# A change to a kernel

A Trainium2 kernel in raw Bass. Each change is traced through the code before it is run; then its result is given, and at the end why.

## The inputs

From the reference program:

~~~python
kernel_name = 'mk_metaformer_d4_conv_nchw256_r4_406051'
~~~

The reference program's inputs, by name, type and shape:

~~~text
x: float32 [8, 64, 16, 16]
L0_conv_Wq: float32 [64, 64]
L0_conv_bq: float32 [64]
L0_conv_Wk: float32 [64, 64]
L0_conv_bk: float32 [64]
L0_conv_Wv: float32 [128, 64]
L0_conv_bv: float32 [128]
L0_conv_Wf: float32 [64, 64]
L0_conv_bf: float32 [64]
L0_conv_bn_gamma: float32 [64]
L0_conv_bn_beta: float32 [64]
L0_conv_bn_mean: float32 [64]
L0_conv_bn_var: float32 [64]
L0_ffn_router_w: float32 [8, 64]
L0_ffn_w1: float32 [8, 64, 64]
L0_ffn_b1: float32 [8, 64]
L0_ffn_w2: float32 [8, 64, 64]
L0_ffn_b2: float32 [8, 64]
L1_conv_qkv_w: float32 [192, 64]
L1_conv_qkv_b: float32 [192]
L1_conv_fc_w: float32 [4, 4]
L1_conv_fc_b: float32 [4]
L1_conv_ln_g: float32 [16]
L1_conv_ln_b: float32 [16]
L1_conv_proj_w: float32 [64, 64]
L1_conv_proj_b: float32 [64]
L1_ffn_gate_w: float32 [64, 16]
L1_ffn_gate_b: float32 [16]
L1_ffn_w1: float32 [16, 64, 128]
L1_ffn_w2: float32 [16, 64, 128]
L1_ffn_w3: float32 [16, 128, 64]
L2_conv_phi_w: float32 [24, 256]
L2_conv_phi_b: float32 [24]
L2_conv_rms_w: float32 [256]
L2_conv_alpha_pre: float32 [1]
L2_conv_alpha_post: float32 [1]
L2_conv_alpha_res: float32 [1]
L2_conv_conv_w: float32 [64, 64, 3, 3]
L2_conv_conv_b: float32 [64]
L2_ffn_router_w: float32 [8, 64]
L2_ffn_w1: float32 [8, 64, 64]
L2_ffn_b1: float32 [8, 64]
L2_ffn_w2: float32 [8, 64, 64]
L2_ffn_b2: float32 [8, 64]
L3_conv_codebook: float32 [256, 64]
L3_ffn_gate_w: float32 [64, 8]
L3_ffn_gate_b: float32 [8]
L3_ffn_W1: float32 [8, 64, 128]
L3_ffn_b1: float32 [8, 128]
L3_ffn_W2: float32 [8, 128, 64]
L3_ffn_b2: float32 [8, 64]
~~~

## The kernel

This version passes the check below. Parts that the changes do not touch are left out, as marked.

~~~python
import concourse.bass as bass
from concourse import mybir
from contextlib import ExitStack
B, C, H, W = 8, 64, 16, 16
P = 128
NT = B * H * W // P
HALF = NT // 2
NPIX = H * W
DILS = (1, 2, 4, 8)
PADX = 8
CODES = 256
EPS_C, EPS_T = 1e-6, 1e-5
MOE = [dict(E=8, D2=64, act="gelu", skip=True, norm=True, swiglu=False),
       dict(E=16, D2=128, act="silu", skip=False, norm=True, swiglu=True),
       dict(E=8, D2=64, act="gelu", skip=True, norm=True, swiglu=False),
       dict(E=8, D2=128, act="gelu", skip=False, norm=False, swiglu=False)]
PACKS = {
    "c0": [("wqkv", P, 256), ("xT", P, NT * C), ("bqkv", P, 256), ("ident", P, P), ("headmask", P, 128),
           ("headmean", P, P), ("blockmask", P, 16)],
    "c1": [("xR", P, NT * C), ("wf", P, 64), ("bf", P, 64), ("bng", P, 64), ("bnb", P, 64),
           ("bnm", P, 64), ("bnv", P, 64)],
    "r": [("rw0", P, 8), ("rw1", P, 16), ("rw2", P, 8), ("rw3", P, 8), ("gb1", P, 16), ("gb3", P, 8),
# ... lines 23 to 33 left out
STAGED = ("m0", "m1", "m2", "m3")
WSCALE = 64.0
CSCALE = 16.0
SPLIT = [("c0", "wqkv"), ("r", "rw0"), ("m0", "w1_0"), ("m0", "w2_0"), ("l1", "qkvw"), ("r", "rw1"), ("m1", "w1_1"),
         ("m1", "wu_1"), ("m1", "w2_1"), ("l2", "convw"), ("r", "rw2"), ("m2", "w1_2"), ("m2", "w2_2"), ("l2", "cbT"),
         ("r", "rw3"), ("m3", "w1_3"), ("m3", "w2_3")]
HALF_PACK = [("identh", P, P), ("rowshift", P, 3 * P), ("sel0", 16, 4 * P), ("sel1", 32, 16 * P), ("sel3", 16, 8 * P)]
def pack_columns(spec):
    at, where = 0, {}
    for name, rows, cols in spec:
        where[name] = (at, rows, cols)
        at += cols
    return where, at
def metaformer(nc: bass.Bass, dram, codebook, out):
    fp32, fp16, i32, u32 = mybir.dt.float32, mybir.dt.float16, mybir.dt.int32, mybir.dt.uint32
    ALU = mybir.AluOpType
    ACT = mybir.ActivationFunctionType
    AX = mybir.AxisListType.X
    ctx = ExitStack()
    with ctx:
        def sb(name, shape, dt=fp32):
            return ctx.enter_context(nc.sbuf_tensor(name, shape, dt))
        def sem(name):
            return ctx.enter_context(nc.semaphore(name))
        packs, K = {}, {}
        kvx_mem = sb("kvx_mem", [P, 3 * (NT + 2 * PADX) * 2 * C])
# ... lines 60 to 73 left out
        WH, WL = {}, {}
# ... lines 75 to 78 left out
        res = sb("res", [P, NT, C])
# ... lines 80 to 90 left out
        big = sb("big", [P, 2 * 2304])
# ... lines 92 to 107 left out
        q1 = sb("q1", [P, NT, C])
        kvx = kvx_mem[:, :].rearrange("p (r x a c) -> p r x a c", r=3, a=2, c=C)
# ... lines 110 to 117 left out
        fx = sb("fx", [P, NT, C])
# ... lines 119 to 139 left out
        rp = sb("rp", [P, NT, 16])
        rk = sb("rk", [P, NT, 16])
        o1 = sb("o1", [P, NT, 16])
        o2 = sb("o2", [P, NT, 16])
        rm = [sb(f"rm{i}", [P, NT]) for i in range(6)]
        c2 = sb("c2", [P, NT, 32], fp16)
        cT = sb("cT", [32, NT * P], fp16)
        b2s = sb("b2s", [16, 2, 64], fp16)
        b2f = sb("b2f", [16, 64])
        DEPTH, LAG = 4, 3
        g = sb("g", [P, DEPTH, 512])
        u = big[:, 0:DEPTH * 512].rearrange("p (a c) -> p a c", a=DEPTH)
        gw = big[:, DEPTH * 512:2 * DEPTH * 512].rearrange("p (a c) -> p a c", a=DEPTH)
        gh, gl = (a[:, :, :].rearrange("p t c -> p (t c)").bitcast(fp16).rearrange("p (a c) -> p a c", a=DEPTH)
                  for a in (q1, fx))
        bank = [ctx.enter_context(nc.psum_tensor(f"bank{i}", [P, 512], fp32)) for i in range(8)]
        loaded = {pk: sem("loaded_" + pk) for pk in packs}
        S = {n: sem(n) for n in (
            "vec_step src_ready high_ready low_ready halves_T chan_act chan_vec wsplit_high wsplit "
            "consts_set qkv_out qkv_in sq_ready qk_normed q_T q_chan kv_out kv_sq "
            "kvn_out heads_ready gate_out gmax_ready gexp_ready gated wf_in wf_out "
            "logits_out sub_ready exp_ready comb_ready comb_T comb_act comb_vec b2_ready "
            "h_out act_out branch_in cb_out weighted unit_high unit_low_vec unit_low_pool second_out acc_in "
            "pool_step guess_ready rstd_ready kv1_out kv1_in shift_out shift_in att_sub att_exp stk_ready mix_set mix_out pb_out pbias_in "
# ... lines 164 to 167 left out
        chunks = 4
        SPL = ["ln0", "ln1", "ln2", "stk", "fln", "ln3", "ln4", "ln5", "ln6", "ln7"]
        TRN = [x for x in SPL if x != "ln4"]
        units = [m["E"] * m["D2"] // P for m in MOE]
        first_unit = [chunks * sum(units[:m]) for m in range(4)]
        def tiles(h, i, k):
            return slice(2 * i + h, 2 * (i + k) + h - 1, 2)
        def low_on_pool(m, k):
            return MOE[m]["swiglu"] or k % 2 == 1
        def lows(m, k, pool):
            before = sum(low_on_pool(a, b) == pool for a in range(m) for b in range(chunks * units[a]))
            return before + sum(low_on_pool(m, b) == pool for b in range(k + 1))
        AFTER_MOE = ("ln2", "ln4", "ln6")
        def chunk_before(m, k, steps):
            c, left = divmod(k - LAG - steps, units[m])
            return c - 1 if left == 0 and 1 <= c < chunks and m < 3 else None
        @block.sync
        def _(sp):
            for pk in ("c0", "r", "m1", "l2", "m3"):
                sp.dma_start(packs[pk], dram[pk]).then_inc(loaded[pk], 16)
            for c in range(chunks):
                sp.wait_ge(S["acc_in"], 3 * chunks + c + 1)
                t = slice(4 * c, 4 * c + 4)
                sp.dma_start(out[:, t, :], res[:, t, :]).then_inc(S["stored"], 16)
            sp.wait_ge(S["stored"], 16 * chunks)
        @block.gpsimd
        def _(pool):
            nc.gpsimd.memset(ones[:, :], 1.0).then_inc(S["consts_set"], 1)
            nc.gpsimd.memset(zrow[:, :], 0.0).then_inc(S["consts_set"], 1)
            for n, (pk, name) in enumerate(SPLIT):
                pool.wait_ge(loaded[pk], 16)
                nc.gpsimd.tensor_scalar(K[name], K[name], WSCALE, 1.0, ALU.mult, ALU.mult)\
                    .then_inc(S["wsplit_high"], 1)
                pool.wait_ge(S["wsplit_high"], 2 * n + 1)
                nc.gpsimd.tensor_copy(WH[name], K[name]).then_inc(S["wsplit_high"], 1)
                pool.wait_ge(S["wsplit_high"], 2 * n + 2)
                nc.gpsimd.tensor_tensor(WL[name], K[name], WH[name], ALU.subtract).then_inc(S["wsplit"], 1)
            pool.wait_ge(S["wsplit"], len(SPLIT))
            pool.wait_ge(S["kv_out"], 1)
            pool.wait_ge(S["halves_T"], 4)
            nc.gpsimd.memset(kvx_mem[:, :], 0.0).then_inc(S["pads_set"], 1)
            steps = [0]
            def pseq(ins):
                steps[0] += 1
                ins.then_inc(S["pool_step"], 1)
                pool.wait_ge(S["pool_step"], steps[0])
            def newton(m, c):
                t = slice(4 * c, 4 * c + 4)
                y, x, w = rstd[:, t], veps[:, t], newt[:, t]
                pool.wait_ge(S["guess_ready"], 3 * m + c + 1)
                for i in range(3):
                    pseq(nc.gpsimd.tensor_tensor(w, y, y, ALU.mult))
                    pseq(nc.gpsimd.tensor_tensor(w, w, x, ALU.mult))
                    pseq(nc.gpsimd.tensor_scalar(w, w, -0.5, 1.5, ALU.mult, ALU.add))
                    last = nc.gpsimd.tensor_tensor(y, y, w, ALU.mult)
                    if i < 2:
                        pseq(last)
                last.then_inc(S["rstd_ready"], 1)
            def unit_lows(m):
                for k in range(chunks * units[m] + LAG + 1):
                    c = chunk_before(m, k, 1)
                    if c is not None:
                        newton(m, c)
                    if k < chunks * units[m] and low_on_pool(m, k):
                        n = first_unit[m] + k
                        pool.wait_ge(S["unit_high"], n + 1)
                        nc.gpsimd.tensor_tensor(gl[:, n % DEPTH, :], gw[:, n % DEPTH, :], gh[:, n % DEPTH, :],
                                                ALU.subtract).then_inc(S["unit_low_pool"], 1)
            for m in range(3):
                unit_lows(m)
            for x in range(NT):
                pool.wait_ge(S["idx_ready"], x + 1)
                nc.gpsimd.indirect_dma_start(
                    out=zq[:, x, :], out_offset=None, in_=codebook,
                    in_offset=bass.IndirectOffsetOnAxis(ap=ix8[:, x, 0:1], axis=0)).then_inc(S["gathered"], 16)
            unit_lows(3)
        @block.scalar
        def _(act):
            for pk in ("c1", "half", "m0", "l1", "m2"):
                act.dma_start(packs[pk], dram[pk]).then_inc(loaded[pk], 16)
            def high(name, c, src=xn):
                act.wait_ge(S["src_ready"], chunks * SPL.index(name) + c + 1)
                nc.scalar.activation(xt[:, 4 * c:4 * c + 4, 0, :], src[:, 4 * c:4 * c + 4, :], ACT.Copy)\
                    .then_inc(S["high_ready"], 1)
            def split(name):
                src = {"stk": stk, "fln": fx}.get(name, xn)
                for c in range(3 if name in AFTER_MOE else 0, chunks):
                    high(name, c, src)
                if name in TRN:
                    act.wait_ge(S["halves_T"], 2 * TRN.index(name) + 1)
                    nc.scalar.activation(xs[:, 0:1024], bank[6][:, :].bitcast(fp16), ACT.Copy)\
                        .then_inc(S["chan_act"], 1)
            def moe(m):
                cfg = MOE[m]
                E = cfg["E"]
                act.wait_ge(S["sub_ready"], m + 1)
                nc.scalar.activation(rp[:, :, 0:E], rl[:, :, 0:E], ACT.Exp).then_inc(S["exp_ready"], 1)
                act.wait_ge(S["comb_T"], 2 * m + 1)
                nc.scalar.activation(cT[0:2 * E, 0:1024], bank[4][0:2 * E, :].bitcast(fp16), ACT.Copy)\
                    .then_inc(S["comb_act"], 1)
                N = chunks * units[m]
                for k in range(N + LAG + 1):
                    n = first_unit[m] + k
                    c = chunk_before(m, k, 3)
                    if c is not None:
                        high(f"ln{2 * m + 2}", c)
                    if k < N:
                        act.wait_ge(S["h_out"], n + 1)
                        if n >= DEPTH:
                            act.wait_ge(S["second_out"], n - DEPTH + 1)
                        if cfg["swiglu"]:
                            nc.scalar.activation(g[:, n % DEPTH, :], bank[k % 2][:, :], ACT.Silu, scale=1 / WSCALE)\
                                .then_inc(S["act_out"], 1)
                        else:
                            nc.scalar.activation(g[:, n % DEPTH, :], bank[k % 4][:, :], ACT.Gelu,
                                                 bias=K[f"b1_{m}"][:, k % units[m]:k % units[m] + 1],
                                                 scale=1 / WSCALE).then_inc(S["act_out"], 1)
                    if 1 <= k <= N:
                        act.wait_ge(S["weighted"], n)
                        nc.scalar.activation(gh[:, (n - 1) % DEPTH, :], gw[:, (n - 1) % DEPTH, :], ACT.Copy)\
                            .then_inc(S["unit_high"], 1)
            split("ln0")
            act.wait_ge(S["qkv_in"], 8)
            nc.scalar.activation(big[:, 0:2048].rearrange("p (t c) -> p t c", c=P), qkv[:, :, 0:P], ACT.Square)\
                .then_inc(S["sq_ready"], 1)
            for j in range(2):
                act.wait_ge(S["q_T"], j + 1)
                nc.scalar.activation(qC[:, 4 * j:4 * j + 4, :], bank[6 + j][:, :], ACT.Copy)\
                    .then_inc(S["q_chan"], 1)
            act.wait_ge(S["gmax_ready"], 1)
            for j in range(4):
                nc.scalar.activation(eg[:, j, :], bank[2 + j // 2][:, 256 * (j % 2):256 * (j % 2) + 256], ACT.Exp,
                                     bias=small[:, 4 + j:5 + j], scale=1.0 / 128,
                                     accum_out=small[:, 8 + j:9 + j]).then_inc(S["gexp_ready"], 1)
            split("ln1")
            act.wait_ge(loaded["r"], 16)
            moe(0)
            split("ln2")
            act.wait_ge(S["pads_set"], 1)
            for n in range(8):
                i, r = n // 2, 2 * (n % 2)
                act.wait_ge(S["shift_out"], n + 1)
                for kv in range(2):
                    nc.scalar.activation(kvx[:, r, PADX:PADX + NT, kv, 16 * i:16 * i + 16],
                                         bank[n][:, :].rearrange("p (x a c) -> p x a c", a=2, c=16)[:, :, kv, :],
                                         ACT.Copy).then_inc(S["shift_in"], 1)
            act.wait_ge(S["att_sub"], 1)
            nc.scalar.activation(le[:, :, :, :, :], lg[:, :, :, :, :], ACT.Exp, scale=8 ** -0.5)\
                .then_inc(S["att_exp"], 1)
            split("stk")
            act.wait_ge(S["cent_ready"], 1)
            nc.scalar.activation(fq[:, :, :], fx[:, :, :], ACT.Square).then_inc(S["fsq_ready"], 1)
            split("fln")
            split("ln3")
            moe(1)
            split("ln4")
            for x in range(NT):
                if x == 8:
                    act.wait_ge(S["cz_ready"], 1)
                    nc.scalar.activation(hx[:, 8:24], co[:, 8:24], ACT.Exp).then_inc(S["ce_ready"], 1)
                    nc.scalar.activation(hx[:, 0:8], co[:, 0:8], ACT.Exp, scale=-1.0).then_inc(S["ce_ready"], 1)
                act.wait_ge(S["stack_T"], x + 1)
                nc.scalar.activation(stack[:, :, x, :], bank[2 + x % 4][:, 0:3 * P].rearrange("p (r t) -> p r t", r=3),
                                     ACT.Copy).then_inc(S["stack_act"], 1)
            split("ln5")
            moe(2)
            split("ln6")
            act.wait_ge(S["zz_ready"], 1)
            for x in range(NT):
                if x >= 2:
                    act.wait_ge(S["dot_in"], x - 1)
                nc.scalar.activation(zc[:, x % 2, :], cc, ACT.Identity, bias=zz[:, x:x + 1])\
                    .then_inc(S["zc_ready"], 1)
# ... lines 341 to 343 left out
        def _(dve):
            V = nc.vector
            steps = [0]
            def seq(ins):
                steps[0] += 1
                ins.then_inc(S["vec_step"], 1)
                dve.wait_ge(S["vec_step"], steps[0])
            def bc(ap, n):
                return ap.unsqueeze(len(ap.shape)).broadcast_to(list(ap.shape) + [n])
            def row(ap, n):
                return ap.unsqueeze(1).broadcast_to([ap.shape[0], n] + list(ap.shape[1:]))
            def guess(dst, src, n):
                bits = seed[:, 0:n]
                seq(V.tensor_scalar(bits, src.bitcast(i32), 1, None, ALU.arith_shift_right))
                return V.tensor_scalar(dst.bitcast(i32), bits, -1.0, float(0x5F3759DF), ALU.mult, ALU.add)
            def rsqrt(dst, src, n):
                seq(guess(dst, src, n))
                bits = seed[:, 0:n]
                tmp = bits.bitcast(fp32)
                for _ in range(3):
                    seq(V.scalar_tensor_tensor(tmp, dst, -0.5, dst, ALU.mult, ALU.mult))
                    seq(V.tensor_tensor(tmp, tmp, src, ALU.mult))
                    seq(V.scalar_tensor_tensor(dst, tmp, 1.5, dst, ALU.add, ALU.mult))
            def low(name, c, src=xn):
                t = slice(4 * c, 4 * c + 4)
                dve.wait_ge(S["high_ready"], chunks * SPL.index(name) + c + 1)
                V.tensor_tensor(xt[:, t, 1, :], src[:, t, :], xt[:, t, 0, :], ALU.subtract)\
                    .then_inc(S["low_ready"], 1)
            def split(name):
                src = {"stk": stk, "fln": fx}.get(name, xn)
                for c in range(3 if name in AFTER_MOE else 0, chunks):
                    low(name, c, src)
                if name in TRN:
                    dve.wait_ge(S["halves_T"], 2 * TRN.index(name) + 2)
                    V.tensor_copy(xs[:, 1024:2048], bank[7][:, :].bitcast(fp16)).then_inc(S["chan_vec"], 1)
            def stats(src, x0, x1, eps):
                for x in range(x0, x1):
                    last = V.bn_stats(bst[:, x, :], src[:, x, :])
                seq(last)
                for x in range(x0, x1):
                    last = V.bn_aggr(mv[:, x, :], bst[:, x, :])
                seq(last)
                seq(V.tensor_scalar_add(veps[:, x0:x1], mv[:, x0:x1, 1], eps))
            def normed(src, x0, x1):
                seq(V.tensor_tensor(xn[:, x0:x1, :], src[:, x0:x1, :], bc(mv[:, x0:x1, 0], C), ALU.subtract))
                for x in range(x0, x1, 4):
                    V.tensor_tensor(xn[:, x:x + 4, :], xn[:, x:x + 4, :], bc(rstd[:, x:x + 4], C), ALU.mult)\
                        .then_inc(S["src_ready"], 1)
            def ln(s, src, eps):
                x0 = 12 if f"ln{s}" in AFTER_MOE else 0
                stats(src, x0, NT, eps)
                rsqrt(rstd[:, x0:NT], veps[:, x0:NT], NT - x0)
                normed(src, x0, NT)
                dve.wait_ge(S["src_ready"], chunks * SPL.index(f"ln{s}") + chunks)
                split(f"ln{s}")
            def routing(m):
                cfg = MOE[m]
                E = cfg["E"]
# ... lines 402 to 410 left out
                seq(V.tensor_reduce(mxl, L, AX, ALU.max))
                V.tensor_tensor(L, L, bc(mxl, E), ALU.subtract).then_inc(S["sub_ready"], 1)
                if cfg["skip"]:
                    V.tensor_tensor(base[:, :, :], res[:, :, :], xn[:, :, :], ALU.add)
# ... lines 415 to 438 left out
                seq(V.tensor_scalar_mul(hi, Pb, CSCALE))
                V.scalar_tensor_tensor(lo, Pb, CSCALE, hi, ALU.mult, ALU.subtract).then_inc(S["comb_ready"], 1)
                if f"b2_{m}" in K:
                    seq(V.tensor_scalar_mul(b2s[:, 0, :], K[f"b2_{m}"], WSCALE))
                    V.scalar_tensor_tensor(b2s[:, 1, :], K[f"b2_{m}"], WSCALE, b2s[:, 0, :], ALU.mult, ALU.subtract)\
                        .then_inc(S["b2_ready"], 1)
                dve.wait_ge(S["comb_T"], 2 * m + 2)
                V.tensor_copy(cT[0:2 * E, 1024:2048], bank[5][0:2 * E, :].bitcast(fp16)).then_inc(S["comb_vec"], 1)
            def moe(m):
                cfg = MOE[m]
                routing(m)
                U = units[m]
                N = chunks * U
                for k in range(N + LAG + 1):
                    n = first_unit[m] + k
                    if k < N:
                        dve.wait_ge(S["act_out"], n + 1)
                        src = g[:, n % DEPTH, :]
                        if cfg["swiglu"]:
                            V.tensor_tensor(u[:, n % DEPTH, :], src, bank[2 + k % 2][:, :], ALU.mult)\
                                .then_inc(S["branch_in"], 1)
                            dve.wait_ge(S["branch_in"], k + 1)
                            src = u[:, n % DEPTH, :]
                        dve.wait_ge(S["cb_out"], n + 1)
                        V.tensor_tensor(gw[:, n % DEPTH, :], src, bank[4 + k % 2][:, :], ALU.mult)\
                            .then_inc(S["weighted"], 1)
                    if 1 <= k <= N and not low_on_pool(m, k - 1):
                        dve.wait_ge(S["unit_high"], n)
                        V.tensor_tensor(gl[:, (n - 1) % DEPTH, :], gw[:, (n - 1) % DEPTH, :],
                                        gh[:, (n - 1) % DEPTH, :], ALU.subtract).then_inc(S["unit_low_vec"], 1)
                    c = chunk_before(m, k, 2)
                    if c is not None:
                        dve.wait_ge(S["rstd_ready"], 3 * m + c + 1)
                        normed(res, 4 * c, 4 * c + 4)
                    c = chunk_before(m, k, 4)
                    if c is not None:
                        low(f"ln{2 * m + 2}", c)
                    if k > LAG and (k - LAG) % U == 0:
                        c = (k - LAG) // U - 1
                        dve.wait_ge(S["second_out"], first_unit[m] + U * (c + 1))
                        src = base if cfg["skip"] else res
                        t = slice(4 * c, 4 * c + 4)
                        acc = bank[6 + c % 2][:, :].rearrange("p (t a c) -> p t a c", a=2, c=C)
                        seq(V.scalar_tensor_tensor(res[:, t, :], acc[:, :, 0, :], 1 / (WSCALE * CSCALE), src[:, t, :],
                                                   ALU.mult, ALU.add))
                        V.scalar_tensor_tensor(res[:, t, :], acc[:, :, 1, :], 1 / (WSCALE * CSCALE), res[:, t, :],
                                               ALU.mult, ALU.add).then_inc(S["acc_in"], 1)
                        if c < 3 and m < 3:
                            dve.wait_ge(S["acc_in"], m * chunks + c + 1)
                            stats(res, 4 * c, 4 * c + 4, EPS_C)
                            guess(rstd[:, t], veps[:, t], 4).then_inc(S["guess_ready"], 1)
                dve.wait_ge(S["acc_in"], (m + 1) * chunks)
            dve.wait_ge(loaded["c0"], 16)
            ln(0, K["xT"].rearrange("p (t c) -> p t c", c=C), EPS_C)
            dve.wait_ge(loaded["c1"], 16)
# ... lines 494 to 511 left out
            for a, dst in ((0, q1[:, :, :]), (1, qk[:, :, 1, :])):
                V.tensor_tensor(dst, qk[:, :, a, :], bc(rq[:, :, a], 64), ALU.mult)\
                    .then_inc(S["qk_normed"], 1)
            dve.wait_ge(S["kv_out"], 1)
            seq(V.tensor_tensor(kvm[:, :, :], bank[4][:, :].rearrange("p (j c) -> p j c", c=P),
                                row(K["headmask"], 4), ALU.mult))
# ... lines 518 to 546 left out
                    last = V.scalar_tensor_tensor(res[q, 8 * j:8 * j + 8, :],
                                                  bank[2 * h + j][q, :].rearrange("p (t c) -> p t c", c=C), 0.0,
                                                  xR[q, 8 * j:8 * j + 8, :], ALU.max, ALU.add)
            seq(last)
            dve.wait_ge(loaded["r"], 16)
            ln(1, res, EPS_T)
            moe(0)
            ln(2, res, EPS_C)
            dve.wait_ge(loaded["l1"], 16)
            dve.wait_ge(S["pads_set"], 1)
            seq(V.tensor_tensor(mix[:, :].rearrange("p (t c) -> p t c", c=16),
                                K["fcmask"].rearrange("p (t c) -> p t c", c=16), bc(K["fcrep"], 16), ALU.mult))
            for h in range(2):
                q = slice(64 * h, 64 * h + 64)
                V.tensor_tensor(mix[q, :], mix[q, :], K["ident"][q, 64 * h:64 * h + 64], ALU.add)
            seq(V.tensor_scalar_mul(projs[:, :], K["projw"], K["lng"]))
            for name, a in (("mix", mix[:, :]), ("projs", projs[:, :])):
                seq(V.tensor_scalar_mul(WH[name], a, WSCALE))
                V.scalar_tensor_tensor(WL[name], a, WSCALE, WH[name], ALU.mult, ALU.subtract)\
# ... lines 566 to 569 left out
                src = bank[n % 4][:, 0:384].rearrange("p (t c) -> p t c", c=192)
                V.scalar_tensor_tensor(q1[:, t, :], src[:, :, 0:64], 1 / WSCALE, row(K["qkvb"][:, 0:64], 2),
                                       ALU.mult, ALU.add)
                V.scalar_tensor_tensor(kvx[:, 1, PADX + 2 * n:PADX + 2 * n + 2, :, :].rearrange("p t a c -> p t (a c)"),
                                       src[:, :, 64:192], 1 / WSCALE, row(K["qkvb"][:, 64:192], 2), ALU.mult, ALU.add)\
                    .then_inc(S["kv1_in"], 1)
            dve.wait_ge(S["kv1_in"], 8)
            dve.wait_ge(S["pb_out"], 1)
            V.tensor_tensor(pbias[:, :], bank[4][:, 0:64], K["projb"], ALU.add).then_inc(S["pbias_in"], 1)
            for r in (1, 0, 2):
                for i, d in enumerate(DILS):
                    if r != 1:
                        dve.wait_ge(S["shift_in"], 2 * (2 * i + r // 2) + 2)
                    pr = big[:, 2304 * (i % 2):2304 * (i % 2) + 768].rearrange("p (x s c) -> p x s c", s=3, c=16)
                    for s in range(3):
                        x0 = PADX + (s - 1) * d
                        last = V.tensor_tensor(pr[:, :, s, :], q1[:, :, 16 * i:16 * i + 16],
                                               kvx[:, r, x0:x0 + NT, 0, 16 * i:16 * i + 16], ALU.mult)
                    seq(last)
# ... lines 589 to 593 left out
            seq(V.tensor_reduce(lm[:, :], lg3, AX, ALU.max))
            V.tensor_tensor(lg3, lg3, bc(lm[:, :], 9), ALU.subtract).then_inc(S["att_sub"], 1)
            dve.wait_ge(S["att_exp"], 1)
            seq(V.tensor_reduce(ls[:, :], le3, AX, ALU.add))
# ... lines 598 to 610 left out
            for c in range(chunks):
                q = slice(32 * c, 32 * c + 32)
                V.tensor_tensor(s3[:, q, :], s3[:, q, :], bc(ls[:, q], 8), ALU.mult).then_inc(S["src_ready"], 1)
            dve.wait_ge(S["src_ready"], chunks * SPL.index("stk") + chunks)
            split("stk")
            V.tensor_tensor(base[:, :, :], res[:, :, :], row(pbias[:, :], NT), ALU.add).then_inc(S["stk_ready"], 1)
            dve.wait_ge(S["mix_out"], 1)
            for h in range(2):
# ... lines 619 to 624 left out
            seq(V.tensor_scalar_mul(small[:, :], small[:, :], 1.0 / 16))
            V.tensor_tensor(f3, f3, bc(small[:, :], 16), ALU.subtract).then_inc(S["cent_ready"], 1)
            dve.wait_ge(S["fsq_ready"], 1)
            seq(V.tensor_reduce(veps[:, :], fq[:, :, :].rearrange("p x (t c) -> p (x t) c", c=16), AX, ALU.add))
            seq(V.tensor_scalar(veps[:, :], veps[:, :], 1.0 / 16, 1e-5, ALU.mult, ALU.add))
            rsqrt(rstd[:, :], veps[:, :], 64)
            for c in range(chunks):
                q = slice(16 * c, 16 * c + 16)
                V.tensor_tensor(f3[:, q, :], f3[:, q, :], bc(rstd[:, q], 16), ALU.mult).then_inc(S["src_ready"], 1)
            dve.wait_ge(S["src_ready"], chunks * SPL.index("fln") + chunks)
            split("fln")
            dve.wait_ge(S["proj_out"], 1)
# ... lines 637 to 662 left out
            M = hx[:, 8:24].rearrange("p (a b) -> p a b", b=4)
            MT = hx[:, 8:24].rearrange("p (a b) -> p b a", b=4)
# ... lines 665 to 684 left out
            ln(6, res, EPS_C)
            dve.wait_ge(S["wsplit"], len(SPLIT))
            V.tensor_tensor(cb2, K["cbT"], K["cbT"], ALU.mult).then_inc(S["cb_sq"], 1)
            seq(V.tensor_tensor(fq[:, :, :], xn[:, :, :], xn[:, :, :], ALU.mult))
            V.tensor_reduce(zz[:, :], fq[:, :, :], AX, ALU.add)
            dve.wait_ge(S["dot_out"], 1)
            V.tensor_scalar_mul(cc, bank[5][:, 0:CODES], WSCALE ** -2).then_inc(S["zz_ready"], 1)
            for x in range(NT):
                n, e = x // 2, x % 2
# ... lines 694 to 696 left out
                V.scalar_tensor_tensor(nd[:, e, :], bank[n % 4][:, 256 * e:256 * e + 256], 2.0 / WSCALE,
                                       zc[:, e, :], ALU.mult, ALU.subtract).then_inc(S["dot_in"], 1)
                dve.wait_ge(S["dot_in"], x + 1)
                seq(V.max(mx8[:, x, :], nd[:, e, :]))
# ... lines 701 to 709 left out
        def _(pe):
            T = nc.tensor
            ident = K["ident"]
            def transposed(name):
                for j in range(2):
                    if name in AFTER_MOE:
                        pe.wait_ge(S["acc_in"], chunks * AFTER_MOE.index(name) + 3 + j)
                    for x in range(8):
                        if x % 4 == 0:
                            pe.wait_ge(S["low_ready"], chunks * SPL.index(name) + 2 * j + x // 4 + 1)
                        mm = T.transpose(bank[6 + j][:, :].bitcast(fp16)[:, P * x:P * x + P],
                                         xt[:, 8 * j + x, :, :].rearrange("p a c -> p (a c)"), K["identh"])
                    mm.then_inc(S["halves_T"], 1)
            def chan_ready(name):
                pe.wait_ge(S["chan_act"], TRN.index(name) + 1)
                pe.wait_ge(S["chan_vec"], TRN.index(name) + 1)
            def project(dst, x, name):
                T.matmul(dst, xs[:, P * x:P * x + P], WH[name], start=True, stop=False)
                return T.matmul(dst, xs[:, P * x:P * x + P], WL[name], start=False, stop=True)
            def split_weights(name):
                pe.wait_ge(S["wsplit"], [b for _, b in SPLIT].index(name) + 1)
            def moe(m):
                cfg = MOE[m]
                E, U = cfg["E"], units[m]
                sel = K["sel1" if m == 1 else "sel3" if m == 3 else "sel0"]
                N = chunks * U
                n0 = first_unit[m]
                def first(k):
                    n, c, un = n0 + k, k // U, k % U
                    hb = 2 if cfg["swiglu"] else 4
                    if k >= hb:
                        pe.wait_ge(S["act_out"], n - hb + 1)
                    if cfg["swiglu"] and k >= 2:
                        pe.wait_ge(S["branch_in"], k - 1)
                    x = xs[:, 512 * c:512 * c + 512]
                    names = [(f"w1_{m}", bank[k % hb])] + ([("wu_1", bank[2 + k % 2])] if cfg["swiglu"] else [])
                    for name, dst in names:
                        T.matmul(dst[:, :], WH[name][:, P * un:P * un + P], x, start=True, stop=False)
                        mm = T.matmul(dst[:, :], WL[name][:, P * un:P * un + P], x, start=False, stop=True)
                    mm.then_inc(S["h_out"], 1)
                def spread(k):
                    n, c, un = n0 + k, k // U, k % U
                    if k >= 2:
                        pe.wait_ge(S["weighted"], n - 1)
                    T.matmul(bank[4 + k % 2][:, :], sel[:, P * un:P * un + P], cT[0:2 * E, 512 * c:512 * c + 512],
                             start=True, stop=True).then_inc(S["cb_out"], 1)
                def second(k):
                    n, c, un = n0 + k, k // U, k % U
                    out_bank = bank[6 + c % 2]
                    if un == 0:
                        if m * chunks + c >= 2:
                            pe.wait_ge(S["acc_in"], m * chunks + c - 1)
                        if not cfg["swiglu"]:
                            for t in range(4):
                                T.matmul(out_bank[:, P * t:P * t + P], cT[0:2 * E, 512 * c + P * t:512 * c + P * t + P],
                                         b2s[:, :, :].rearrange("p a c -> p (a c)"), start=(t == 0), stop=False,
                                         skip_group_check=True)
                    pe.wait_ge(S["unit_high"], n + 1)
                    for part, a in ((gh, 0), (gl, 1)):
                        if a == 1:
                            on_pool = low_on_pool(m, k)
                            pe.wait_ge(S["unit_low_pool" if on_pool else "unit_low_vec"], lows(m, k, on_pool))
                        for t in range(4):
                            for b, w in ((0, WH), (1, WL)):
                                mm = T.matmul(out_bank[:, P * t + 64 * b:P * t + 64 * b + 64],
                                              part[:, n % DEPTH, P * t:P * t + P],
                                              w[f"w2_{m}"][:, 64 * un:64 * un + 64],
                                              start=(cfg["swiglu"] and un == 0 and t == 0 and a == 0 and b == 0),
                                              stop=(un == U - 1 and a == 1), skip_group_check=True)
                    mm.then_inc(S["second_out"], 1)
                chan_ready(f"ln{2 * m + 1}")
                split_weights(f"w2_{m}")
                for x in range(NT):
                    mm = project(bank[5][:, E * x:E * x + E], x, f"rw{m}")
                mm.then_inc(S["logits_out"], 1)
                first(0)
                first(1)
                pe.wait_ge(S["comb_ready"], m + 1)
                for j in range(2):
                    for x in range(8):
                        mm = T.transpose(bank[4 + j][0:2 * E, :].bitcast(fp16)[:, P * x:P * x + P],
                                         c2[:, 8 * j + x, 0:2 * E], K["identh"])
                    mm.then_inc(S["comb_T"], 1)
                pe.wait_ge(S["comb_act"], m + 1)
                pe.wait_ge(S["comb_vec"], m + 1)
                if not cfg["swiglu"]:
                    pe.wait_ge(S["b2_ready"], [1, 0, 2, 3][m])
                for k in range(N + LAG):
                    if 2 <= k < N:
                        first(k)
                    if k < N:
                        spread(k)
                    if k >= LAG:
                        second(k - LAG)
            pe.wait_ge(loaded["half"], 16)
            transposed("ln0")
            chan_ready("ln0")
            split_weights("wqkv")
            for n in range(8):
                if n >= 4:
                    pe.wait_ge(S["qkv_in"], n - 3)
                for e in range(2):
                    mm = project(bank[n % 4][:, 256 * e:256 * e + 256], 2 * n + e, "wqkv")
                mm.then_inc(S["qkv_out"], 1)
            pe.wait_ge(S["qk_normed"], 1)
            for i in range(HALF):
                mm = T.transpose(bank[6 + i // 4][:, P * (i % 4):P * (i % 4) + P],
                                 q1[:, 2 * i:2 * i + 2, :], ident)
                if i % 4 == 3:
                    mm.then_inc(S["q_T"], 1)
            pe.wait_ge(S["qk_normed"], 2)
            for h in range(2):
                for j in range(4):
                    for e in range(2):
                        tt = 2 * (2 * j + e) + h
                        mm = T.matmul(bank[4][64 * h:64 * h + 64, P * j:P * j + P], qkv[:, tt, 64:128],
                                      qkv[:, tt, 128:256], start=(j == 0 and e == 0), stop=(j == 3 and e == 1),
                                      skip_group_check=True)
            mm.then_inc(S["kv_out"], 1)
            pe.wait_ge(S["kv_sq"], 1)
            T.matmul(bank[5][:, 0:64], K["headmean"], kvs[:, :], start=True, stop=True).then_inc(S["kvn_out"], 1)
            pe.wait_ge(S["heads_ready"], 1)
            pe.wait_ge(S["q_chan"], 2)
            for bd, b0 in ((bdg, 2), (bdc, 0)):
                for j in range(4):
                    mm = T.matmul(bank[b0 + j // 2][:, 256 * (j % 2):256 * (j % 2) + 256], bd[:, j, :, :].rearrange("p a c -> p (a c)"),
                                  qC[:, 2 * j:2 * j + 2, :], start=True, stop=True)
            mm.then_inc(S["gate_out"], 1)
            pe.wait_ge(S["gated"], 4)
            pe.wait_ge(S["wf_in"], 1)
            pe.wait_ge(S["consts_set"], 1)
            for h in range(2):
                q = slice(64 * h, 64 * h + 64)
                for j in range(2):
# ... lines 844 to 846 left out
                    for x in range(8):
                        mm = T.matmul(bank[2 * h + j][q, 64 * x:64 * x + 64],
                                      qkg[q, :, :].rearrange("p j (y x) -> p (j y) x", x=W)[:, :, 8 * j + x],
                                      wfs[q, :], start=False, stop=True, skip_group_check=True)
            mm.then_inc(S["wf_out"], 1)
            transposed("ln1")
            moe(0)
# ... lines 854 to 859 left out
            for n in range(8):
                if n >= 4:
                    pe.wait_ge(S["kv1_in"], n - 3)
                for e in range(2):
                    mm = project(bank[n % 4][:, 192 * e:192 * e + 192], 2 * n + e, "qkvw")
                mm.then_inc(S["kv1_out"], 1)
            pe.wait_ge(S["kv1_in"], 8)
            pe.wait_ge(S["pbias_in"], 1)
            for n in range(8):
                i = n // 2
                mm = T.matmul(bank[n][:, :], K["shift"][:, P * n:P * n + P],
                              kvx[:, 1, PADX:PADX + NT, :, 16 * i:16 * i + 16], start=True, stop=True)
                mm.then_inc(S["shift_out"], 1)
            for name, weight, done in (("stk", "mix", "mix_out"), ("fln", "projs", "proj_out")):
                transposed(name)
                chan_ready(name)
                for x in range(NT):
                    mm = project(bank[x // 8][:, 64 * (x % 8):64 * (x % 8) + 64], x, weight)
                mm.then_inc(S[done], 1)
            transposed("ln3")
            moe(1)
            pe.wait_ge(S["low_ready"], chunks * SPL.index("ln4") + chunks)
            for x in range(NT):
                if x >= 4:
                    pe.wait_ge(S["stack_act"], x - 3)
                T.matmul(bank[2 + x % 4][:, 0:3 * P], xt[:, x, :, :].rearrange("p a c -> p (a c)"), K["rowshift"],
                         start=True, stop=True).then_inc(S["stack_T"], 1)
                if x == 3:
                    pe.wait_ge(S["xsum_ready"], 1)
# ... lines 889 to 899 left out
            for x in range(NT):
# ... lines 901 to 910 left out
                if x in (8, NT - 1):
                    mm.then_inc(S["conv_out"], 1)
            transposed("ln5")
            moe(2)
# ... lines 915 to 927 left out
def kernel(**inputs):
# ... lines 929 to 944 left out
    for name, src in (("bf", "bf"), ("bng", "bn_gamma"), ("bnb", "bn_beta"), ("bnm", "bn_mean"), ("bnv", "bn_var")):
# ... lines 946 to 971 left out
    parts["lng"] = np.tile(v["L1_conv_ln_g"], 8)[:, None]
    parts["lnb"] = np.broadcast_to(np.tile(v["L1_conv_ln_b"], 8)[:, None], (P, P))
# ... lines 974 to 988 left out
    for name, E, per, size in (("sel0", 8, 2, 1.0), ("sel1", 16, 1, 1 / WSCALE), ("sel3", 8, 1, 1.0)):
        expert = np.arange(E // per * P) // (P // per)
        parts[name] = (np.tile(np.arange(E), 2)[:, None] == expert[None, :]) * size
    def pack(spec, dtype):
        where, width = pack_columns(spec)
        a = np.zeros((P, width), dtype)
        for name, (at, rows, cols) in where.items():
            a[0:rows, at:at + cols] = parts[name].astype(dtype) if dtype != np.float32 else parts[name]
        return a
# ... lines 998 to 1003 left out
    for name, a in arrays.items():
        dram[name[3:]] = nc.dram_tensor(name, a.shape, mybir.dt.from_np(a.dtype), kind="ExternalInput").ap()
    codebook = dram.pop("codebook")
    out = nc.dram_tensor("out_tokens", (P, NT, C), mybir.dt.float32, kind="ExternalOutput").ap()
# ... lines 1008 to 1012 left out
~~~

## The check

Each version is built for the chip and then run in the instruction-level simulator with its race detector on. The run must end, and the outputs must be finite and agree with the reference within bounds. A version can fail by a data race, a semaphore race, a deadlock, NaN or inf, wrong values, a read of memory that it has not written, or a refusal by the build. The simulator fills memory that was never written with NaN and refuses most reads of bytes that still belong to an earlier tile. The race detector takes semaphore waits and drains, with what follows from them, as order. Queue order serves between TensorE's matmuls and transposes, except in the row-tile case below; on another engine it does not order a compute instruction's write after an earlier compute instruction's read, whatever the distance. It also counts as data races, when nothing orders them, two engines on one PSUM bank and 32-partition quadrant, reads included; two matmuls from different row tiles of one tiling mode into one bank and quadrant; and two Pool instructions in which different Q7 cores both read or both write the same 16 partitions, the cores being counted from each operand's start partition. A wait on an engine's compute instruction covers its earlier compute instructions. Most reads of SBUF or PSUM bytes last written under another tensor's name are refused, padding included.

## Change 1, to the kernel above

~~~diff
--- before.py
+++ after.py
@@ -146,12 +146,14 @@
         cT = sb("cT", [32, NT * P], fp16)
         b2s = sb("b2s", [16, 2, 64], fp16)
         b2f = sb("b2f", [16, 64])
-        DEPTH, LAG = 4, 3
-        g = sb("g", [P, DEPTH, 512])
-        u = big[:, 0:DEPTH * 512].rearrange("p (a c) -> p a c", a=DEPTH)
-        gw = big[:, DEPTH * 512:2 * DEPTH * 512].rearrange("p (a c) -> p a c", a=DEPTH)
-        gh, gl = (a[:, :, :].rearrange("p t c -> p (t c)").bitcast(fp16).rearrange("p (a c) -> p a c", a=DEPTH)
-                  for a in (q1, fx))
+        DEPTH = 8
+        HIGH_LAG, LOW_LAG, LAG = 2, 3, 5
+        ring = DEPTH * 512
+        g = kvx_mem[:, 0:ring].rearrange("p (a c) -> p a c", a=DEPTH)
+        gw = kvx_mem[:, ring:2 * ring].rearrange("p (a c) -> p a c", a=DEPTH)
+        gh = kvx_mem[:, 2 * ring:5 * ring // 2].bitcast(fp16).rearrange("p (a c) -> p a c", a=DEPTH)
+        gl = kvx_mem[:, 5 * ring // 2:3 * ring].bitcast(fp16).rearrange("p (a c) -> p a c", a=DEPTH)
+        u = big[:, 0:ring].rearrange("p (a c) -> p a c", a=DEPTH)
         bank = [ctx.enter_context(nc.psum_tensor(f"bank{i}", [P, 512], fp32)) for i in range(8)]
         loaded = {pk: sem("loaded_" + pk) for pk in packs}
         S = {n: sem(n) for n in (
@@ -202,10 +204,6 @@
                 nc.gpsimd.tensor_copy(WH[name], K[name]).then_inc(S["wsplit_high"], 1)
                 pool.wait_ge(S["wsplit_high"], 2 * n + 2)
                 nc.gpsimd.tensor_tensor(WL[name], K[name], WH[name], ALU.subtract).then_inc(S["wsplit"], 1)
-            pool.wait_ge(S["wsplit"], len(SPLIT))
-            pool.wait_ge(S["kv_out"], 1)
-            pool.wait_ge(S["halves_T"], 4)
-            nc.gpsimd.memset(kvx_mem[:, :], 0.0).then_inc(S["pads_set"], 1)
             steps = [0]
             def pseq(ins):
                 steps[0] += 1
@@ -233,8 +231,13 @@
                         pool.wait_ge(S["unit_high"], n + 1)
                         nc.gpsimd.tensor_tensor(gl[:, n % DEPTH, :], gw[:, n % DEPTH, :], gh[:, n % DEPTH, :],
                                                 ALU.subtract).then_inc(S["unit_low_pool"], 1)
-            for m in range(3):
-                unit_lows(m)
+            unit_lows(0)
+            pool.wait_ge(S["second_out"], chunks * units[0])
+            for x in (0, PADX + NT):
+                nc.gpsimd.memset(kvx[:, :, x:x + PADX, :, :].rearrange("p r x a c -> p r (x a c)"), 0.0)\
+                    .then_inc(S["pads_set"], 1)
+            unit_lows(1)
+            unit_lows(2)
             for x in range(NT):
                 pool.wait_ge(S["idx_ready"], x + 1)
                 nc.gpsimd.indirect_dma_start(
@@ -268,7 +271,7 @@
                 N = chunks * units[m]
                 for k in range(N + LAG + 1):
                     n = first_unit[m] + k
-                    c = chunk_before(m, k, 3)
+                    c = chunk_before(m, k, 4)
                     if c is not None:
                         high(f"ln{2 * m + 2}", c)
                     if k < N:
@@ -282,9 +285,10 @@
                             nc.scalar.activation(g[:, n % DEPTH, :], bank[k % 4][:, :], ACT.Gelu,
                                                  bias=K[f"b1_{m}"][:, k % units[m]:k % units[m] + 1],
                                                  scale=1 / WSCALE).then_inc(S["act_out"], 1)
-                    if 1 <= k <= N:
-                        act.wait_ge(S["weighted"], n)
-                        nc.scalar.activation(gh[:, (n - 1) % DEPTH, :], gw[:, (n - 1) % DEPTH, :], ACT.Copy)\
+                    if HIGH_LAG <= k < N + HIGH_LAG:
+                        n -= HIGH_LAG
+                        act.wait_ge(S["weighted"], n + 1)
+                        nc.scalar.activation(gh[:, n % DEPTH, :], gw[:, n % DEPTH, :], ACT.Copy)\
                             .then_inc(S["unit_high"], 1)
             split("ln0")
             act.wait_ge(S["qkv_in"], 8)
@@ -301,9 +305,9 @@
                                      accum_out=small[:, 8 + j:9 + j]).then_inc(S["gexp_ready"], 1)
             split("ln1")
             act.wait_ge(loaded["r"], 16)
+            act.wait_ge(S["wsplit"], len(SPLIT))
             moe(0)
             split("ln2")
-            act.wait_ge(S["pads_set"], 1)
             for n in range(8):
                 i, r = n // 2, 2 * (n % 2)
                 act.wait_ge(S["shift_out"], n + 1)
@@ -462,11 +466,12 @@
                         dve.wait_ge(S["cb_out"], n + 1)
                         V.tensor_tensor(gw[:, n % DEPTH, :], src, bank[4 + k % 2][:, :], ALU.mult)\
                             .then_inc(S["weighted"], 1)
-                    if 1 <= k <= N and not low_on_pool(m, k - 1):
-                        dve.wait_ge(S["unit_high"], n)
-                        V.tensor_tensor(gl[:, (n - 1) % DEPTH, :], gw[:, (n - 1) % DEPTH, :],
-                                        gh[:, (n - 1) % DEPTH, :], ALU.subtract).then_inc(S["unit_low_vec"], 1)
-                    c = chunk_before(m, k, 2)
+                    if LOW_LAG <= k < N + LOW_LAG and not low_on_pool(m, k - LOW_LAG):
+                        n -= LOW_LAG
+                        dve.wait_ge(S["unit_high"], n + 1)
+                        V.tensor_tensor(gl[:, n % DEPTH, :], gw[:, n % DEPTH, :], gh[:, n % DEPTH, :],
+                                        ALU.subtract).then_inc(S["unit_low_vec"], 1)
+                    c = chunk_before(m, k, 3)
                     if c is not None:
                         dve.wait_ge(S["rstd_ready"], 3 * m + c + 1)
                         normed(res, 4 * c, 4 * c + 4)
@@ -478,10 +483,8 @@
                         dve.wait_ge(S["second_out"], first_unit[m] + U * (c + 1))
                         src = base if cfg["skip"] else res
                         t = slice(4 * c, 4 * c + 4)
-                        acc = bank[6 + c % 2][:, :].rearrange("p (t a c) -> p t a c", a=2, c=C)
-                        seq(V.scalar_tensor_tensor(res[:, t, :], acc[:, :, 0, :], 1 / (WSCALE * CSCALE), src[:, t, :],
-                                                   ALU.mult, ALU.add))
-                        V.scalar_tensor_tensor(res[:, t, :], acc[:, :, 1, :], 1 / (WSCALE * CSCALE), res[:, t, :],
+                        acc = bank[6 + c % 2][:, 0:256].rearrange("p (t c) -> p t c", c=C)
+                        V.scalar_tensor_tensor(res[:, t, :], acc, 1 / (WSCALE * CSCALE), src[:, t, :],
                                                ALU.mult, ALU.add).then_inc(S["acc_in"], 1)
                         if c < 3 and m < 3:
                             dve.wait_ge(S["acc_in"], m * chunks + c + 1)
@@ -553,7 +556,6 @@
             moe(0)
             ln(2, res, EPS_C)
             dve.wait_ge(loaded["l1"], 16)
-            dve.wait_ge(S["pads_set"], 1)
             seq(V.tensor_tensor(mix[:, :].rearrange("p (t c) -> p t c", c=16),
                                 K["fcmask"].rearrange("p (t c) -> p t c", c=16), bc(K["fcrep"], 16), ALU.mult))
             for h in range(2):
@@ -576,6 +578,7 @@
             dve.wait_ge(S["kv1_in"], 8)
             dve.wait_ge(S["pb_out"], 1)
             V.tensor_tensor(pbias[:, :], bank[4][:, 0:64], K["projb"], ALU.add).then_inc(S["pbias_in"], 1)
+            dve.wait_ge(S["pads_set"], 2)
             for r in (1, 0, 2):
                 for i, d in enumerate(DILS):
                     if r != 1:
@@ -734,6 +737,7 @@
                 sel = K["sel1" if m == 1 else "sel3" if m == 3 else "sel0"]
                 N = chunks * U
                 n0 = first_unit[m]
+                ahead = 0 if cfg["swiglu"] else 1
                 def first(k):
                     n, c, un = n0 + k, k // U, k % U
                     hb = 2 if cfg["swiglu"] else 4
@@ -761,9 +765,10 @@
                             pe.wait_ge(S["acc_in"], m * chunks + c - 1)
                         if not cfg["swiglu"]:
                             for t in range(4):
-                                T.matmul(out_bank[:, P * t:P * t + P], cT[0:2 * E, 512 * c + P * t:512 * c + P * t + P],
-                                         b2s[:, :, :].rearrange("p a c -> p (a c)"), start=(t == 0), stop=False,
-                                         skip_group_check=True)
+                                for b in range(2):
+                                    T.matmul(out_bank[:, 64 * t:64 * t + 64],
+                                             cT[0:2 * E, 512 * c + P * t:512 * c + P * t + P], b2s[:, b, :],
+                                             start=(t == 0 and b == 0), stop=False, skip_group_check=True)
                     pe.wait_ge(S["unit_high"], n + 1)
                     for part, a in ((gh, 0), (gl, 1)):
                         if a == 1:
@@ -771,7 +776,7 @@
                             pe.wait_ge(S["unit_low_pool" if on_pool else "unit_low_vec"], lows(m, k, on_pool))
                         for t in range(4):
                             for b, w in ((0, WH), (1, WL)):
-                                mm = T.matmul(out_bank[:, P * t + 64 * b:P * t + 64 * b + 64],
+                                mm = T.matmul(out_bank[:, 64 * t:64 * t + 64],
                                               part[:, n % DEPTH, P * t:P * t + P],
                                               w[f"w2_{m}"][:, 64 * un:64 * un + 64],
                                               start=(cfg["swiglu"] and un == 0 and t == 0 and a == 0 and b == 0),
@@ -795,8 +800,8 @@
                 if not cfg["swiglu"]:
                     pe.wait_ge(S["b2_ready"], [1, 0, 2, 3][m])
                 for k in range(N + LAG):
-                    if 2 <= k < N:
-                        first(k)
+                    if 2 <= k + ahead < N:
+                        first(k + ahead)
                     if k < N:
                         spread(k)
                     if k >= LAG:
~~~

### Trace

1. The diff, in order.
- DEPTH goes 4→8, LAG 3→5; HIGH_LAG=2, LOW_LAG=3. `g`, `gw`, `gh`, `gl` move into `kvx_mem`; `u` takes `big[:, 0:4096]`.
- Pool: the full `kvx_mem` memset goes, with its waits on `wsplit`, `kv_out`, `halves_T`. Two pad memsets follow `unit_lows(0)` and `second_out`.
- Act: `high` at step 4, `gh` copy two units late, `wsplit` wait before `moe(0)`, `pads_set` wait gone.
- DVE: `gl` three units late, `normed` at step 3, one accumulator read of 256 columns, `pads_set` wait moved and raised to 2.
- PE: `first` one unit further ahead without swiglu; both weight halves accumulate into 64 columns per tile.

2. Layout. `kvx_mem` has 3·32·2·64 = 12288 fp32 columns. `ring` = 4096: g 0–4095, gw 4096–8191, gh 8192–10239, gl 10240–12287, each half holding 4096 fp16. It fits exactly. `big` has 4608 columns, and `u` covers the 4096 that the old u and gw covered. All views keep the tensor name `kvx_mem`.

3. What held `kvx_mem` before `moe(0)`? The allocation lines are left out, but the removed waits name the earlier users. The old memset could run once `wsplit`=17, `kv_out`=1 and `halves_T`=4, so everything earlier in that tensor was dead then. Act's new `act.wait_ge(S["wsplit"], len(SPLIT))` covers the splits. The first g write also waits `h_out`, which PE raises after `chan_ready("ln1")`, so after the fourth `halves_T` and `kv_out`. DVE's gw write waits `act_out`, Act's gh waits `weighted`, Pool's gl waits `unit_high`: all inherit these. The three removed waits are thus replaced. `b1_m` must already have survived the old memset, so gelu's bias is not erased by the rings.

4. Slot reuse. Act at n≥8 waits `second_out` ≥ n−7, that is unit n−8 complete. For n=8 that is value 1. PE's `second(0)` waited on `unit_high` and the low counter, which follow every other engine's read of g, gw and gh in slot 0. DVE, Pool and the gh copy inherit it through `act_out` and `weighted`. `u` slot reuse follows the same chain. First units of the four MoEs are 0, 16, 80, 96, so n%8 runs on without a jump.

5. Can the longer pipeline deadlock? For m=0, U=4, N=16. PE at k=5 issues first(6), spread(5), second(0). second(0) needs the high copy from Act trip 2 and the low from DVE trip 3. DVE trip 3 needs act_out(3) and cb_out(3), whose matmuls PE issued at k≤3. In the middle, PE k=12: second(7) is a Pool low needing unit_high(7), Act trip 9, fed by first(9) at k=8. Last trip k=20: second(15) needs Act trip 17 and, being odd, the Pool counter. Swiglu keeps first(k), two banks, and needs only act_out and branch_in of k−2. No cycle.

6. The chunk steps. DVE finishes chunk 0 at k=9 (LAG+4) and gives `guess_ready`; Pool runs newton at k=10, DVE `normed` at 12, Act `high` at 13, DVE `low` at 13. Could DVE trip 12 wait for Pool while Pool waits for DVE? Before newton Pool does lows through k=9; unit 9 needs Act trip 11, which needs nothing from DVE trip 12. Act trip 13 waits for trip 12's `src_ready`; trip 12 needs act_out only through unit 12. Chunk 2: accumulator at 17, newton 18, normed 20, high and low 21, inside range(22). The guess of the next chunk at 13 comes after the `rstd_ready` wait at 12, so `seed` is ordered too.

7. `n -= HIGH_LAG` and `n -= LOW_LAG` alter a name that is recomputed each trip; later lines use k, c and `first_unit`. At k=17, Act copies unit 15; at k=18 the DVE's even/odd test uses unit 15 and skips it. Every unit is produced once. PE's `2 <= k + ahead < N` gives first(2) at k=1 and first(15) at k=14: no gap or repeat.

8. PSUM sums. Does the folded layout lose a partial sum? Gelu: start only at t=0, b=0. The Trainium skill (PSUM) says `first_mm` clears bits over the whole bank on the written quadrants, and a later matmul overwrites where clear and adds where set. So t=0,b=1 adds; t=1,b=0 overwrites and b=1 adds. The w2 matmuls have no start and add. Swiglu starts once at un=0, t=0, a=0, b=0, likewise before any other column is set. Bias `b2s[:, b, :]` is [16,64] against cT's 16 rows: high plus low, as the old DVE addition gave.

9. The accumulator read: 256 columns as (4,64), same scale, one `acc_in` per chunk. The dropped `seq` ordered the two res writes, now one; `stats` waits on `acc_in`. DVE's `second_out` wait follows earlier `weighted`, covering older reads of res. PE re-enters the bank only after `acc_in` m·4+c−1.

10. Pads. Pool waits `second_out` ≥ 16, after all `moe(0)` ring reads. x=0 and x=24 zero columns x 0–7 and 24–31 in all three r: legal Pool SBUF writes, same cores. Interior x 8–23 is filled by DVE for r=1 (n 0–7, two columns each) and by Act for r=0,2, every 16-channel group and both kv. Is any unzeroed byte read? Shift matmuls read only the r=1 interior; DVE's dilated reads come after `pads_set` ≥ 2. Both increments are Pool's and the wait needs the full total, so no mixing.

11. Act's kvx writes lost `pads_set`, but `shift_out` follows PE's `moe(0)` work and `kv1_in`, so ring readers are finished; the bytes are disjoint from the pads. DVE's kvx writes follow its `second_out` wait. `moe(1)` rewrites `kvx_mem` after the attention, through `h_out` after `transposed("ln3")`. Whether a later view of `kvx_mem` must outlive an MoE lies in left-out lines (lines 110 to 117 and 119 to 139).

12. Forecast. No printed line yields a race, a cycle or an unwritten read. The riskiest access is Act's first g write, closed by the `wsplit` wait plus `h_out`. What remains is an unseen alias or a rounding shift that moves a codebook choice, both unlikely. A pass is expected.

Verdict before the run: it passes the check (chance of passing: 84 in 100).

### Result

The version passed the check.

## Why change 1 passed

A near version failed with a data race:

~~~text
RaceCondition: Single-core race (core 0)
WRITE(kvx_mem) without proper synchronization with prior op READ(kvx_mem) which is Pool instruction #31, but this WRITE is only synchronized with Pool instructions through #19.
Prior Instruction I-117 :  PL TensorTensor wait:S[wsplit_high]>=16 out=[dt.float16@wu_1_low_set:[[2048, 128], [1, 2048]]] in=[dt.float32@kvx_mem_set+6912:[[12288, 128], [1, 2048]], dt.float16@wu_1_high_set:[[2048, 128], [1, 2048]]] op=AluOpType.subtract  update:S[wsplit]++1
[cut]
~~~

From that version to this one:

~~~diff
--- before.py
+++ after.py
@@ -272,5 +272,5 @@
                 for k in range(N + LAG + 1):
                     n = first_unit[m] + k
-                    c = chunk_before(m, k, 3)
+                    c = chunk_before(m, k, 4)
                     if c is not None:
                         high(f"ln{2 * m + 2}", c)
@@ -306,4 +306,5 @@
             split("ln1")
             act.wait_ge(loaded["r"], 16)
+            act.wait_ge(S["wsplit"], len(SPLIT))
             moe(0)
             split("ln2")
~~~

The easiest place to break was the first use of the rings. `g`, `gw` and `gh` now lie in `kvx_mem`, where the Pool weight splits still read staged weights. The removed memset had held later use behind `pool.wait_ge(S["wsplit"], len(SPLIT))`; Act's new `act.wait_ge(S["wsplit"], len(SPLIT))` before `moe(0)` takes its place. DVE's `gw` waits `act_out`, Act's `gh` follows on Act's own queue, and Pool's `gl` waits `unit_high`, so all inherit it.

The near version lacked that line. Its message names Pool #31, the `wu_1` subtract waiting `wsplit_high>=16` (entry n=7), which reads columns 6912 to 8959. That overlaps `gw` (4096 to 8191) and `gh` (8192 to 10239). Three Pool instructions per entry put #19 at n=3, `w2_0`: likely the writer was covered only through PE's `split_weights("w2_0")`, `wsplit` at least 4. The writer is cut; likely `gh` of unit 0, or `gw` of slot 5. The rule, from the check and the message, is that a write needs semaphore order after another engine's earlier read.

The other differing line, step 3 to 4, bears on another fault. At 3, Act trip 12 would wait `src_ready` from DVE trip 12, which waits `act_out` from that Act trip: a cycle by the code. The near version held it too, but the message shown reports only the race.

On a chip. No chip run of this version is shown, and a pass in the simulator leaves that open.

The trace in hindsight. Step 3 decided it: it set the new `wsplit` wait against the removed memset's three waits and followed the inheritance to `gw`, `gh` and `gl`. The message confirms that danger, though its pair overlaps `gw` and `gh`, while step 12 named the first `g` write. Step 6's trips (9, 10, 12, 13, and 21 for chunk 2) recount correctly and close the cycle that a `high` at step 3 would make. Step 3 inferred dead bytes from the old waits because the allocation lines are left out. Step 11 left open a view of `kvx_mem` living across an MoE, and step 12 a rounding shift in a codebook choice; the pass settles both for the check's inputs in the simulator.

To carry over. When work buffers move into memory that another engine still reads as staging, and a memset that held the waits is removed, check that the first writer waits for the last staging read, not only for the entries its own stage needs.
